# A change to a kernel

A Trainium2 kernel in raw Bass. Each change is traced through the code before it is run; then its result is given, and at the end why.

## The inputs

From the reference program:

~~~python
kernel_name = 'mk_gnn_preln_d2_gnn_r64_59b6d0'
~~~

The reference program's inputs, by name, type and shape:

~~~text
x: float32 [100000, 64]
src: int32 [50000]
dst: int32 [50000]
edge_attr_32: float32 [50000, 32]
L0_gnn_u: float32 [16, 1]
L0_gnn_W1: float32 [97, 128]
L0_gnn_b1: float32 [128]
L0_gnn_W2: float32 [128, 64]
L0_gnn_b2: float32 [64]
L1_gnn_W: float32 [64, 64]
L1_gnn_b: float32 [64]
~~~

## The kernel

This version passes the check below. Parts that the changes do not touch are left out, as marked.

~~~python
from contextlib import ExitStack
import concourse.bass as bass
from concourse import mybir
F32 = mybir.dt.float32
I32 = mybir.dt.int32
U32 = mybir.dt.uint32
BF16 = mybir.dt.bfloat16
F16 = mybir.dt.float16
ALU = mybir.AluOpType
ACT = mybir.ActivationFunctionType
AX = mybir.AxisListType
P = 128
N = 100000
E = 50000
FE = 32
D = 64
HID = 128
EPS = 1e-5
COLS = 512
POS = P * COLS
BT = 4
BLK = BT * P
BLOCKS = -(-E // BLK)
PAIRS = BLOCKS // 2
STEP = 1024
UNIT = 128
PER = 8
WP = 112
CONST = (125, 122)
# ... lines 30 to 35 stand in the diff
PAD = GROUPS * UNIT
DUMMY = STEP
ROWS = BLOCKS * STEP + DUMMY
# ... lines 39 to 44 left out
XRING = 8
HRING = 2
RRING = 4
# ... lines 48 to 64 stand in the diff
        def ps(name, shape):
            return ctx.enter_context(nc.psum_tensor(name, shape, F32))
        def sem(name):
            return ctx.enter_context(nc.semaphore(name))
        def several(name, k):
            return [sem(f"{name}_{b_}") for b_ in range(k)]
        def two(name):
            return several(name, 2)
        ident = sb("ident", [P, P])
        one = sb("one", [P, P])
        one_b = sb("one_b", [P, P], BF16)
        pos_i = sb("pos_i", [P, COLS], I32)
        pos_f = sb("pos_f", [P, COLS])
        next_pos = sb("next_pos", [P, COLS])
        low_i = sb("low_i", [P, COLS], I32)
        dummy_f = sb("dummy_f", [P, COLS])
        prow_i = sb("prow_i", [P, P], I32)
        flip = sb("flip", [P, 7, P])
        psign_i = sb("psign_i", [P, 1], I32)
# ... lines 84 to 92 stand in the diff
        limit_i = sb("limit_i", [1, GROUPS], I32)
        limit = sb("limit", [1, GROUPS])
        pad_rec = sb("pad_rec", [P, DUMMY // P * D])
# ... lines 96 to 102 left out
        b_bc = sb("b_bc", [P, D])
# ... lines 104 to 109 left out
        mask = [sb(f"mask{s}", [P, 1]) for s in range(2)]
# ... lines 111 to 128 left out
        side_out = sb("side_out", [P, 2])
        side_in = sb("side_in", [P, 2])
        row_f = sb("row_f", [1, P])
# ... lines 132 to 139 stand in the diff
        gi = [sb(f"gi{s}", [P, COLS], I32) for s in range(2)]
        share = sb("share", [P, COLS])
        sx = sb("sx", [P, COLS], I32)
        rn = [sb(f"rn{s}", [P, COLS]) for s in range(2)]
        low_node_i = sb("low_node_i", [P, 2], I32)
        low_node = sb("low_node", [P, 1])
        bound = sb("bound", [P, SPAN])
        bound_u = sb("bound_u", [P, SPAN])
# ... lines 148 to 154 stand in the diff
        start_row = [sb(f"start_row{s}", [1, GROUPS], I32) for s in range(2)]
        start_f = sb("start_f", [1, GROUPS])
        wrong = sb("wrong", [P, 6])
        wrong1 = sb("wrong1", [P, 1])
        fast = sb("fast", [1, 1], I32)
        xa = [sb(f"xa{b_}", [P, BT, D]) for b_ in range(XRING)]
        source_i = sb("source_i", [P, BT], I32)
        stage_i = sb("stage_i", [P, BT], I32)
        c_rows = [sb(f"c_rows{b_}", [96, 2 * BLK]) for b_ in range(2)]
# ... lines 164 to 174 stand in the diff
        mv = [sb(f"mv{b_}", [P, BT, 2]) for b_ in range(2)]
        sd = [sb(f"sd{b_}", [P, BT]) for b_ in range(2)]
        rstd = [sb(f"rstd{b_}", [P, BT]) for b_ in range(2)]
        nmr = [sb(f"nmr{b_}", [P, BT]) for b_ in range(2)]
        hn = [sb(f"hn{b_}", [P, BT, D]) for b_ in range(2)]
        agg = [sb(f"agg{b_}", [P, 2 * P]) for b_ in range(2)]
        whole = sb("whole", [P, BT, D])
        part = sb("part", [P, BT, D])
        gagg = sb("gagg", [D + 1, BLK])
        p_g = [ps(f"p_g{b_}", [P, BLK]) for b_ in range(2)]
        p_z = [ps(f"p_z{b_}", [P, BLK]) for b_ in range(2)]
        p_m = [ps(f"p_m{b_}", [P, BLK]) for b_ in range(2)]
# ... lines 187 to 193 left out
        s_pool = sem("pool_step")
# ... lines 195 to 207 left out
        s_base = sem("starts_summed")
# ... lines 209 to 212 left out
        s_tail = sem("tail_filled")
# ... lines 214 to 222 left out
        s_wts = sem("weights_ready")
        pool_blocks = sem("pool_blocks")
        pe_blocks = sem("pe_blocks")
# ... lines 226 to 237 stand in the diff
        d_in = [two(f"dense_in{s}") for s in range(2)]
        d_out = [several(f"dense_out{s}", ORING) for s in range(2)]
        stat_ok, var_ok, sd_ok, rstd_ok = sem("stat_ok"), sem("var_ok"), sem("sd_ok"), sem("rstd_ok")
# ... lines 241 to 264 left out
        def win_count(k):
            return sum(16 * PER // (2 if j < BLOCKS else 1) for j in range(k % WRING, k + 1, WRING))
        def delta(k):
            side, n = divmod(k, BLOCKS)
            return p_d[side][n % len(p_d[side])][:, 0:BT * D].rearrange("p (t d) -> p t d", d=D)
        high_half = [t[:, :, :].rearrange("p t d -> p (t d)").bitcast(BF16).rearrange("p (t d w) -> p t d w", t=BT, w=2)[:, :, :, 1] for t in rest]
        rec_words, win_words = [words(t) for t in rec], [words(t) for t in win]
        def rows_of(table, side, k):
            at = table[STEP * 2 * k:STEP * (2 * k + 2), :]
            if side == 0:
                return at.rearrange("(b p t) d -> p b (t d)", b=2, p=P)
            return at.rearrange("(s p) d -> p s d", p=P)
        def looped_rows(table, m):
            return table[bass.ds(STEP * m, STEP), :].rearrange("(q p t) d -> p q (t d)", p=P, t=2)
        def buf_rows(tile, b_=0):
            return tile[:, b_, :].rearrange("p (q r) -> p q r", q=4)
        def pair_rows(tile, side):
            if side == 0:
# ... lines 283 to 289 stand in the diff
            sp.wait_ge(s_pad, 1)
            full = HALF_E // COLS
            for h in range(2):
# ... lines 293 to 296 left out
            for to, of in ((0, 0), (1, 2), (2, 1)):
                sp.dma_start(w1_s[FE * to:FE * (to + 1), :], W1[FE * of:FE * (of + 1), :]).then_inc(s_w, 16)
# ... lines 299 to 305 left out
            sp.dma_start(b_bc[:, :], b.partition_broadcast(P)).then_inc(s_w, 16)
# ... lines 307 to 309 left out
            for t, a in ((dn_i, dst), (ds_i, src)):
                sp.dma_start(t[0:full, :], as_rows(a[0:full * COLS])).then_inc(s_dstl, 16)
                sp.dma_start(t[full:full + 1, 0:E - full * COLS], as_row(a[full * COLS:E])).then_inc(s_dstl, 16)
            sp.dma_start(pair[0:full - 1, :], as_rows(dst[COLS - 1:COLS - 1 + (full - 1) * COLS])[:, 0:2]).then_inc(s_dstl, 16)
# ... lines 314 to 320 stand in the diff
                sp.wait_ge(s_row, nth)
                sp.dma_start(as_rows(rows_src[r]), tile[:, :]).then_inc(s_rw, 16)
            store_row(0, tm, 1)
# ... lines 324 to 326 left out
            def windows(side, m):
                g = BLOCKS * side + m
                starts = start_row[side][0:1, PER * m:PER * (m + 1) if side == 0 else PER * m + PER // 2]
                _, at = nc.values_load_multi_w_load_instructions(starts, engines=[mybir.EngineType.SP], min_val=0, max_val=E,
                                                                 skip_runtime_bounds_check_because="each start is a count of rows, lowered to its limit on the chip")
                for n in range(AHEAD + 1) if m == 0 else [min(m + AHEAD, BLOCKS - 1)]:
                    stored = BLOCKS * side + n
                    sp.wait_ge(rec_out[stored % RRING], 16 * (stored // RRING + 1))
                if g >= WRING:
                    sp.wait_ge(expanded, g - WRING + 1)
                for q in range(PER // 2):
                    if side == 0:
# ... lines 339 to 345 stand in the diff
                if side == 0 and k == PAIRS - 1:
                    sp.dma_start(din[k % 2][:, 0, :], x[STEP * 2 * k:STEP * (2 * k + 1), :].rearrange("(p t) d -> p (t d)", p=P)).then_inc(d_in[side][k % 2], 16)
                    sp.dma_start(din[k % 2][0:(N - STEP * (2 * k + 1)) // 8, 1, :], x[STEP * (2 * k + 1):N, :].rearrange("(p t) d -> p (t d)", t=8)).then_inc(d_in[side][k % 2], 16)
# ... lines 349 to 353 left out
            for k in range(2):
                for r in range(3):
                    sp.dma_start(c_rows[k][FE * r:FE * (r + 1), :],
                                 rows_src[r, 2 * BLK * k:2 * BLK * (k + 1)].partition_broadcast(FE)).then_inc(rows_in[k], 16)
            for n in range(BLOCKS + SRC_PUT + 2):
                if n == SRC_WIN:
                    sp.wait_ge(s_preset, WRING)
                    sp.wait_ge(s_tail, 64)
                    sp.wait_ge(s_start, 1)
                if (n - SRC_HOT) % 2 == 0 and valid(n - SRC_HOT):
                    load_dense(0, (n - SRC_HOT) // 2, x)
                if valid(n - SRC_WIN):
                    windows(0, n - SRC_WIN)
                if (n - SRC_PUT) % 2 == 0 and valid(n - SRC_PUT):
                    store_dense(0, (n - SRC_PUT) // 2, T)
            for b_ in range(ORING):
                sp.wait_ge(d_out[0][b_], 16 * ((PAIRS - 1 - b_) // ORING + 1))
# ... lines 371 to 376 stand in the diff
                    if (n - DST_HOT) % 2 == 0 and valid(n - DST_HOT):
                        load_dense(1, (n - DST_HOT) // 2, T)
                    if (n - DST_PUT) % 2 == 0 and valid(n - DST_PUT):
                        store_dense(1, (n - DST_PUT) // 2, out)
                for b_ in range(ORING):
                    sp.wait_ge(d_out[1][b_], 16 * ((PAIRS - 1 - b_) // ORING + 1))
            with sp.Else():
                def dense(side, table, to):
                    def step(n):
# ... lines 386 to 392 left out
                        sp.dma_start(looped_rows(to, n), buf_rows(dout[0])).then_inc(g_dense_out[side], 16)
# ... lines 394 to 398 left out
                def load_records(side):
                    with nc.sync.Fori(0, BLOCKS) as n:
                        if side == 0:
                            sp.dma_start(rec[0][:, :, :].rearrange("p t r -> p (t r)"),
                                         recs[side][bass.ds(BLK * n, BLK), :].rearrange("(p t) r -> p (t r)", t=BT)).then_inc(g_row_in[side], 16)
                        else:
                            sp.dma_start(rec[0][:, :, 0:D], recs[side][bass.ds(BLK * n, BLK), 0:D].rearrange("(p t) d -> p t d", t=BT)).then_inc(g_row_in[side], 16)
                        sp.wait_ge(g_sent[side], 16 * BT * (n + 1))
                        sp.sem_inc(sp_steps, 1)
                for slot in range(RRING):
                    sp.wait_ge(rec_out[slot], 16 * ((BLOCKS - 1 - slot) // RRING + 1))
# ... lines 410 to 422 left out
                with nc.sync.Fori(0, BLOCKS) as n:
                    sp.dma_start(c_rows[0][0:D, 0:BLK], rows_dst[0, bass.ds(BLK * n, BLK)].partition_broadcast(D)).then_inc(g_c, 16)
                    sp.wait_ge(g_rec, n + 1)
                    sp.dma_start(recs[1][bass.ds(BLK * n, BLK), 0:D].rearrange("(p t) d -> p t d", t=BT), whole[:, :, :]).then_inc(g_stored, 16)
# ... lines 427 to 430 left out
        def _(pool):
            g = nc.gpsimd
            step = [0]
            def link(ins):
                step[0] += 1
                ins.then_inc(s_pool, 1)
                pool.wait_ge(s_pool, step[0])
            link(g.iota(pos_i[:, :], [[1, COLS]], base=0, channel_multiplier=COLS))
            link(g.iota(psign_i[:, :], [[1, 1]], base=0, channel_multiplier=1))
            link(g.iota(prow_i[:, :], [[1, P]], base=0, channel_multiplier=0))
            for m in range(7):
                g.iota(flip[:, m, :].bitcast(I32), [[2 ** (6 - m), P]], base=64, channel_multiplier=0).then_inc(s_flip, 1)
            pool.wait_ge(s_flip, 7)
            link(g.memset(dn_i[:, :], PAD))
            g.memset(ds_i[:, :], 0).then_inc(s_dpad, 1)
            pool.wait_ge(s_dpad, 1)
# ... lines 447 to 452 stand in the diff
            link(g.tensor_copy(limit[:, :], limit_i[:, :]))
            link(g.iota(base_i[:, :], [[1, GROUPS]], base=0, channel_multiplier=0))
            link(g.tensor_copy(group_of[:, :], base_i[:, :]))
            link(g.tensor_scalar(span_f[:, :], prow_i[:, 0:SPAN], 0.5, None, ALU.add))
# ... lines 457 to 460 left out
            link(g.memset(pad_rec[:, :], -1.0))
            link(g.memset(gagg[D:D + 1, :], 1.0))
            link(g.memset(wd[:, :, :], 0.0))
            for t in rec:
                link(g.memset(t[:, :, :], 0.0))
            link(g.memset(ident[:, :], 0.0))
            link(g.memset(less[:, 0:1], 0.0))
            g.affine_select(out=ident[:, :], in_=ident[:, :], compare_op=ALU.not_equal, fill=1.0, base=0,
                                 pattern=[[-1, P]], channel_multiplier=1).then_inc(s_const, 1)
# ... lines 470 to 475 left out
            g.tensor_copy(ds_f[:, :], ds_i[:, :]).then_inc(s_dplane, 1)
            pool.wait_ge(s_dplane, 1)
            pool.wait_ge(s_bound, 1)
            for k in range(SPAN):
                link(g.tensor_scalar(above[:, k, :], group_of[:, :], bound_u[:, k:k + 1], None, ALU.is_gt))
            pool.wait_ge(s_signs, SPAN)
            link(g.tensor_scalar(less[:, 1:SPAN + 1], signs[:, :], 0.5, COLS / 2, ALU.mult, ALU.add))
            g.tensor_tensor(in_group[:, :], less[:, 1:SPAN + 1], less[:, 0:SPAN], ALU.subtract).then_inc(s_above, 1)
            pool.wait_ge(s_near, 1)
            link(g.tensor_tensor(over2[:, :], limit[:, :], start_f[:, :], ALU.subtract))
            link(g.tensor_scalar(over[:, :], over2[:, :], 0.0, None, ALU.max))
            link(g.tensor_tensor(over[:, :], limit[:, :], over[:, :], ALU.subtract))
            link(g.tensor_copy(start_row[1][:, :], over[:, :]))
            link(g.tensor_scalar(over2[:, :], over2[:, :], 0.0, None, ALU.is_lt))
            link(g.tensor_tensor(over[:, 0:LAST], start_f[:, 1:LAST + 1], start_f[:, 0:LAST], ALU.subtract))
# ... lines 491 to 501 stand in the diff
                pool.wait_ge(s_preset, r + 1)
            def gather_attr(n):
                if n >= XRING:
                    pool.wait_ge(turned, n - XRING + 1)
                for t in range(BT):
                    g.indirect_dma_start(
                        out=xa[n % XRING][:, t, 0:FE], out_offset=None, in_=edge_attr,
                        in_offset=bass.IndirectOffsetOnAxis(ap=gi[0][:, BT * n + t:BT * n + t + 1], axis=0)).then_inc(gathered[n % XRING], 16)
            def gather_x(n):
                k = BLOCKS + n
                if n < XRING:
                    pool.wait_ge(turned, k - XRING + 1)
                else:
                    pool.wait_ge(h_ok, n - XRING + 1)
                for t in range(BT):
                    g.indirect_dma_start(
                        out=xa[k % XRING][:, t, :], out_offset=None, in_=T,
                        in_offset=bass.IndirectOffsetOnAxis(ap=gi[1][:, BT * n + t:BT * n + t + 1], axis=0)).then_inc(gathered[k % XRING], 16)
# ... lines 520 to 525 stand in the diff
                pool.wait_ge(table_ok, 1)
                for n in range(BLOCKS):
                    gather_x(n)
            with pool.Else():
                def scatter(side, table):
                    with g.Fori(0, BLOCKS) as n:
                        pool.wait_ge(g_row_ok[side], n + 1)
                        pool.sem_inc(pool_blocks, 1)
                        for t in range(BT):
                            g.indirect_dma_start(
                                out=table, out_offset=bass.IndirectOffsetOnAxis(ap=stage_i[:, t:t + 1], axis=0),
# ... lines 537 to 539 left out
                with g.Fori(0, BLOCKS) as n:
                    pool.wait_ge(g_edge, n + 1)
                    pool.sem_inc(pool_blocks, 1)
                    for t in range(BT):
                        g.indirect_dma_start(
                            out=source_i[:, t:t + 1], out_offset=None, in_=src.rearrange("(e a) -> e a", a=1),
                            in_offset=bass.IndirectOffsetOnAxis(ap=stage_i[:, t:t + 1], axis=0)).then_inc(g_source, 16)
                    pool.wait_ge(g_source, 16 * BT * (n + 1))
                    pool.sem_inc(pool_blocks, 1)
                    for t in range(BT):
                        g.indirect_dma_start(
                            out=xa[0][:, t, :], out_offset=None, in_=T,
                            in_offset=bass.IndirectOffsetOnAxis(ap=source_i[:, t:t + 1], axis=0)).then_inc(g_x, 16)
                scatter(1, out)
        @block.scalar
        def _(act):
# ... lines 556 to 572 left out
            act.wait_ge(s_base, 1)
# ... lines 574 to 577 left out
            def scale_attr(n):
                act.wait_ge(gathered[n % XRING], 16 * BT * (n // XRING + 1))
                for t in range(BT):
                    last = s.activation(xa[n % XRING][:, t, FE:2 * FE], xa[n % XRING][:, t, 0:FE], ACT.Copy,
                                        scale=share[:, BT * n + t:BT * n + t + 1])
                last.then_inc(scaled, 1)
            def upper_windows(m):
                g = BLOCKS + m
                starts = start_row[1][0:1, PER * m + PER // 2:PER * (m + 1)]
                _, at = nc.values_load_multi_w_load_instructions(starts, engines=[mybir.EngineType.Activation], min_val=0, max_val=E,
                                                                 skip_runtime_bounds_check_because="each start is a count of rows, lowered to its limit on the chip")
                for n in range(AHEAD + 1) if m == 0 else [min(m + AHEAD, BLOCKS - 1)]:
                    stored = BLOCKS + n
# ... lines 591 to 597 stand in the diff
                    s.dma_start(c_rows[k % 2][FE * r:FE * (r + 1), :],
                                rows_src[r, 2 * BLK * k:2 * BLK * (k + 1)].partition_broadcast(FE)).then_inc(rows_in[k % 2], 16)
            def hidden(n):
                act.wait_ge(z_ok, n + 1)
                if n >= 2:
                    act.wait_ge(m_ok, n - 1)
                s.activation(hid[n % 2][:, :].rearrange("p (t n) -> p n t", n=P), p_z[n % 2][:, :].rearrange("p (n t) -> p n t", t=BT),
                             ACT.Relu, bias=bias_z[:, :]).then_inc(hid_ok, 1)
            def upper(k):
                act.wait_ge(m_ok, k + 1)
                if k >= RRING:
                    act.wait_ge(rec_out[k % RRING], 16 * (k // RRING))
                s.copy(rec_words[k % RRING][:, :, 0:D], delta(k)).then_inc(upper_ok, 1)
            def middle(side, n):
                k = BLOCKS * side + n
# ... lines 613 to 623 stand in the diff
            from_columns(gi[0], p_t).then_inc(s_gi, 1)
            act.wait_ge(s_bound, 2)
            count_below(nodef)
# ... lines 627 to 631 left out
            from_columns(rn[0], p_g[1])
# ... lines 633 to 635 left out
            for n in range(BLOCKS + SRC_REC):
                if valid(n - 1):
                    hidden(n - 1)
                if n % 2 == 0 and n >= 2 and valid(n + 2):
                    load_rows((n + 2) // 2)
                if valid(n + 2):
                    scale_attr(n + 2)
                if n == 3:
                    act.wait_ge(s_base, 2)
                    for h, row in enumerate(p_s[0]):
                        last = s.copy(start_f[:, 400 * h:400 * (h + 1)], row[0:1, 0:400])
                    last.then_inc(s_near, 1)
                if valid(n - SRC_REC):
                    middle(0, n - SRC_REC)
# ... lines 650 to 656 stand in the diff
            def normalize(n):
                k = BLOCKS + n
                act.wait_ge(norm_ok, n + 1)
                if n >= 2:
                    act.wait_ge(ht_ok, n - 1)
                for t in range(BT):
                    last = s.activation(hn[n % 2][:, t, :], xa[k % XRING][:, t, :], ACT.Relu,
                                        bias=nmr[n % 2][:, t:t + 1], scale=rstd[n % 2][:, t:t + 1])
                last.then_inc(h_ok, 1)
            def take_turned(n):
                act.wait_ge(ht_ok, n + 1)
                if n >= 2:
                    act.wait_ge(m_ok, BLOCKS + n - 1)
                s.copy(agg[n % 2][:, :], p_g[n % 2][:, 0:2 * P]).then_inc(hts_ok, 1)
            act.wait_ge(s_fast, 1)
            with act.If(act.value_load(fast[0:1, 0:1], min_val=0, max_val=1)):
                for n in range(BLOCKS + DST_WIN):
                    if valid(n - 1):
                        normalize(n - 1)
                    if valid(n):
# ... lines 677 to 688 stand in the diff
                with s.Fori(0, BLOCKS) as n:
                    act.wait_ge(g_var, n + 1)
                    s.activation(sd[0][:, :], mv[0][:, :, 1], ACT.Sqrt, bias=eps_t[:, :]).then_inc(g_sd, 1)
# ... lines 692 to 697 left out
        def _(dve):
            step = [0]
            v = nc.vector
            def link(ins):
                step[0] += 1
                ins.then_inc(s_v, 1)
                dve.wait_ge(s_v, step[0])
# ... lines 705 to 715 left out
            def row_of_empty():
                dve.wait_ge(s_w, 192)
                link(v.scalar_tensor_tensor(bias_z[:, :], w1u[:, :], u_s[:, 0:1], b1_s[:, :], ALU.mult, ALU.add))
                v.tensor_scalar(r0[:, :], bias_z[:, :].to_broadcast([P, P]), 0.0, None, ALU.max).then_inc(s_r0, 1)
# ... lines 720 to 752 left out
            def bounds(first_node_i):
# ... lines 754 to 756 left out
                v.tensor_scalar(bound[:, :], bound_u[:, :], float(UNIT), UNIT / 2 - 0.5, ALU.mult, ALU.add).then_inc(s_bound, 1)
            def rows_above():
                for k in range(SPAN):
                    v.tensor_scalar(above[:, k, :], group_of[:, :], bound_u[:, k:k + 1], None, ALU.is_gt)
                dve.wait_ge(s_signs, SPAN * 2)
                link(v.tensor_scalar(less[:, 1:SPAN + 1], signs[:, :], 0.5, COLS / 2, ALU.mult, ALU.add))
                v.tensor_tensor(in_group[:, :], less[:, 1:SPAN + 1], less[:, 0:SPAN], ALU.subtract).then_inc(s_above, 1)
# ... lines 764 to 820 left out
            def sort(to_turn, turned_by, beside=lambda t: None):
# ... lines 822 to 839 left out
                def exchange_halves(d, of=None, half_of=None, last=False, turned_next=False):
# ... lines 841 to 848 left out
                    first, _ = pairs(first_b, d)
                    apart, _ = pairs(apart_b, d)
                    v.tensor_tensor(first, lo, hi, ALU.is_ge)
                    step[0] += 1
                    v.tensor_tensor(apart, hlo, hhi, ALU.subtract).then_inc(s_v, 1)
# ... lines 854 to 893 left out
            def decode(side):
                link(v.tensor_scalar(srcs_i[:, :], sorted_in[:, :].bitcast(I32), 2 ** LOW - 1, None, ALU.bitwise_and))
                link(v.scalar_tensor_tensor(gidx_f[:, :], half_a[:, :], float(HALF_E), srcs_i[:, :], ALU.mult, ALU.add))
                v.tensor_scalar(gidx_f[:, :], gidx_f[:, :], float(E - 1), None, ALU.min).then_inc(s_tt[side], 1)
# ... lines 898 to 907 left out
            def prepare(side, ka, kb):
# ... lines 909 to 911 left out
                v.tensor_tensor(tm[:, 0:1], nodef[:, 0:1], side_in[:, 0:1], ALU.is_equal).then_inc(s_row, 1)
                dve.wait_ge(s_row, 1 + 3 * side)
                if side == 0:
# ... lines 915 to 918 left out
                    v.tensor_scalar(td[:, :], td[:, :], BIG, None, ALU.mult).then_inc(s_row, 1)
# ... lines 920 to 925 left out
                if side == 0:
# ... lines 927 to 932 left out
                    v.tensor_scalar(hb[:, :], ha[:, :], -1.0, 1.0, ALU.mult, ALU.add).then_inc(s_row, 1)
# ... lines 934 to 952 left out
            def scans(n):
# ... lines 954 to 960 left out
                f, c, at = feats[n % 2], c_rows[n // 2 % 2], BLK * (n % 2)
                first = carry[:, 0:1] if n == 0 else feats[(n - 1) % 2][:, BLK - 1:BLK]
                v.tensor_tensor_scan(f[0:64, :], c[0:64, at:at + BLK], p_g[n % 2][0:64, :], first[0:64],
                                     ALU.mult, ALU.add)
                v.tensor_tensor_scan(f[64:96, :], c[64:96, at:at + BLK], p_g[n % 2][0:32, :], first[64:96],
                                     ALU.min, ALU.max).then_inc(feats_ok, 1)
            def remainder(k):
                dve.wait_ge(upper_ok, k + 1)
                if k >= 2:
                    dve.wait_ge(middle_ok, k - 1)
                v.tensor_tensor(rest[k % 2][:, :, :], delta(k), rec_words[k % RRING][:, :, 0:D], ALU.subtract).then_inc(rest_ok, 1)
# ... lines 972 to 1000 stand in the diff
                v.tensor_tensor(hot[0:WP, :, 2, :].rearrange("p q (n i) -> p q n i", i=2),
                                nodes[:, UNIT // 2:UNIT, :].unsqueeze(1).to_broadcast([WP, loads, UNIT // 2, 2]),
                                near[:, :, 1, :].unsqueeze(2).to_broadcast([WP, loads, UNIT // 2, 2]), ALU.is_equal).then_inc(hot_ok, 1)
            def add_dense(side, m):
                k, pair_, b_ = BLOCKS * side + m, m // 2, m % 2
                dve.wait_ge(expanded, k + 1)
                if b_ == 0:
# ... lines 1008 to 1010 left out
                to = p_e[side][m % len(p_e[side])]
                if side == 0:
                    ins = v.tensor_tensor(dout[pair_ % ORING][:, b_, :], to[:, :], din[pair_ % 2][:, b_, :], ALU.add)
                else:
                    ins = v.scalar_tensor_tensor(dout[pair_ % ORING][:, b_, :], to[:, :], 0.0, din[pair_ % 2][:, b_, :], ALU.max, ALU.add)
                ins.then_inc(added, 1)
            for n in range(BLOCKS + SRC_ADD):
                if valid(n):
                    scans(n)
# ... lines 1020 to 1030 stand in the diff
                    rows_above()
                if n == 3:
                    group_starts()
                    v.reduce_sum(wrong1[:, :], wrong[:, :], AX.X).then_inc(s_wrong, 1)
                if n == 5:
                    dve.wait_ge(s_wsum, 1)
                    v.tensor_scalar(fast[:, :], p_u[0:1, COLS - 1:COLS], 0.0, None, ALU.is_equal).then_inc(s_fast, 1)
# ... lines 1038 to 1040 left out
            with dve.If(dve.value_load(fast[0:1, 0:1], min_val=0, max_val=1)):
                def moments(n):
                    k = BLOCKS + n
                    dve.wait_ge(gathered[k % XRING], 16 * BT * (k // XRING + 1))
                    for t in range(BT):
                        last = v.bn_stats(stat[n % 2][:, t, :], xa[k % XRING][:, t, :])
# ... lines 1047 to 1051 left out
                def norm(n):
# ... lines 1053 to 1056 left out
                    dve.wait_ge(rstd_ok, n + 1)
                    v.scalar_tensor_tensor(nmr[n % 2][:, :], mv[n % 2][:, :, 0], -1.0, rstd[n % 2][:, :],
                                           ALU.mult, ALU.mult).then_inc(norm_ok, 1)
# ... lines 1060 to 1075 stand in the diff
                step[0] = links
                dve.wait_ge(s_col, 2)
                def dense(side, row):
                    def step(n, parts=1):
                        dve.wait_ge(g_dense_in[side], 16 * (n + parts))
                        v.tensor_tensor(dout[0][:, 0, :].rearrange("p (q d) -> p q d", d=D),
                                        din[0][:, 0, :].rearrange("p (q d) -> p q d", d=D),
                                        row[:, :].unsqueeze(1).to_broadcast([P, 2 * BT, D]), ALU.add).then_inc(g_dense_ok[side], 1)
# ... lines 1084 to 1088 left out
                def stage_rows(side):
                    with v.Fori(0, BLOCKS) as n:
# ... lines 1091 to 1097 left out
                        v.tensor_copy(stage_i[:, :], sx[:, bass.ds(BT * n, BT)]).then_inc(g_row_ok[side], 1)
# ... lines 1099 to 1113 left out
                with v.Fori(0, BLOCKS) as n:
                    v.tensor_copy(stage_i[:, :], gi[1][:, bass.ds(BT * n, BT)]).then_inc(g_edge, 1)
# ... lines 1116 to 1127 left out
                    v.scalar_tensor_tensor(nmr[0][:, :], mv[0][:, :, 0], -1.0, rstd[0][:, :], ALU.mult, ALU.mult).then_inc(g_norm, 1)
# ... lines 1129 to 1131 left out
                    v.tensor_tensor_scan(gagg[0:D, :], c_rows[0][0:D, 0:BLK], p_g[0][0:D, :], carry[0:D, 0:1],
                                         ALU.mult, ALU.add).then_inc(g_agg, 1)
                    dve.wait_ge(g_agg, n + 1)
                    v.tensor_copy(carry[0:D, :], gagg[0:D, BLK - 1:BLK]).then_inc(g_carry, 1)
                    dve.wait_ge(g_y, n + 1)
                    v.scalar_tensor_tensor(whole[:, :, :], p_m[0][:, 0:BT * D].rearrange("p (t d) -> p t d", d=D), 0.0,
                                           relub[:, :].unsqueeze(1).to_broadcast([P, BT, D]),
                                           ALU.max, ALU.subtract).then_inc(g_rec, 1)
# ... lines 1140 to 1145 left out
        def _(pe):
            mm = nc.tensor.matmul
# ... lines 1148 to 1157 left out
            def sum_starts(side, nth):
# ... lines 1159 to 1163 left out
                last.then_inc(s_base, 1)
# ... lines 1165 to 1175 left out
            def between_turns(t):
                if t == 7:
                    sum_starts(1, 1)
                elif t == 5:
                    pe.wait_ge(s_r0, 1)
                    mm(p_g[0][:, 0:D], r0[:, :], w2_s[:, :], start=True, stop=True)
                    tr(p_g[1][:, 0:D], w_s[:, :], ident[0:D, 0:D]).then_inc(s_pw, 1)
            def index_turns(side):
# ... lines 1184 to 1187 left out
                mm(p_u[:, 259:260], shifted[:, 2:P + 2], side_out[:, 1:2], start=True, stop=True).then_inc(s_pt[side], 1)
# ... lines 1189 to 1191 left out
            tr(p_u[0:1, 0:P], rowmax[:, :], ident[:, :]).then_inc(s_pt[0], 1)
            pe.wait_ge(s_tt[0], 18)
            mm(p_u[:, 256:257], pmax[0:1, 0:P], one[0:1, 0:1], start=True, stop=True).then_inc(s_pt[0], 1)
# ... lines 1195 to 1212 left out
            def layer1(n):
# ... lines 1214 to 1217 left out
                mm(p_z[n % 2][:, :], w1_s[:, :], feats[n % 2][:, :], start=True, stop=True).then_inc(z_ok, 1)
            def layer2(n):
                pe.wait_ge(hid_ok, n + 1)
                if n >= 2:
                    pe.wait_ge(rest_ok, n - 1)
                mm(p_m[n % 2][:, 0:BT * D], one_b[0:3, :], nc3[0:3, :, :].rearrange("p q d -> p (q d)"), start=True, stop=False)
                for t in range(BT):
                    last = mm(p_m[n % 2][:, D * t:D * (t + 1)], hid[n % 2][:, P * t:P * (t + 1)], w2_s[:, :], start=False, stop=t == BT - 1)
                last.then_inc(m_ok, 1)
            def expand(side, m):
                k = BLOCKS * side + m
                ring = p_e[side]
                to = ring[m % len(ring)]
                if side == 1 or m >= 2:
                    pe.wait_ge(added, max(k - len(ring) + 1, BLOCKS * side))
                    if side == 0:
                        keep_busy(to)
# ... lines 1235 to 1250 stand in the diff
            turn_attr(0)
            for n in range(BLOCKS + SRC_EXP):
                if valid(n + 1):
# ... lines 1254 to 1256 left out
                if n == 5:
                    pe.wait_ge(s_wrong, 1)
                    mm(p_u[0:1, COLS - 1:COLS], wrong1[:, 0:1], one[:, 0:1], start=True, stop=True).then_inc(s_wsum, 1)
                if valid(n - SRC_EXP):
                    expand(0, n - SRC_EXP)
                if valid(n - 1):
                    layer2(n - 1)
                if valid(n):
                    layer1(n)
            pe.wait_ge(s_fast, 1)
            with pe.If(pe.value_load(fast[0:1, 0:1], min_val=0, max_val=1)):
                def turn_h(n):
# ... lines 1269 to 1271 left out
                    for h in range(2):
                        last = tr(p_g[n % 2][:, P * h:P * (h + 1)], hn[n % 2][:, 2 * h:2 * h + 2, :].rearrange("p t d -> p (t d)"), ident[:, :])
                    last.then_inc(ht_ok, 1)
# ... lines 1275 to 1281 stand in the diff
                    last.then_inc(m_ok, 1)
                for n in range(BLOCKS + DST_EXP):
                    if valid(n - DST_EXP):
                        expand(1, n - DST_EXP)
                    if valid(n - DST_CONV):
                        conv(n - DST_CONV)
                    if valid(n - 1):
# ... lines 1289 to 1322 left out
~~~

## The check

Each version is built for the chip and then run in the instruction-level simulator with its race detector on. The run must end, and the outputs must be finite and agree with the reference within bounds. A version can fail by a data race, a semaphore race, a deadlock, NaN or inf, wrong values, a read of memory that it has not written, or a refusal by the build. The simulator fills memory that was never written with NaN and refuses most reads of bytes that still belong to an earlier tile.

## Change 1, to the kernel above

~~~diff
--- before.py
+++ after.py
@@ -30,6 +30,8 @@
 AHEAD = 2
 REC = 98
 KEY = 96
+REC1 = 66
+KEY1 = 64
 GROUPS = 800
 SPAN = 12
 LAST = BLOCKS * PER
@@ -48,17 +50,18 @@
 WRING = 4
 ORING = 3
 SRC_REC, SRC_WIN, SRC_HOT, SRC_EXP, SRC_ADD, SRC_PUT = 2, 5, 7, 8, 9, 11
-DST_TAKE, DST_CONV, DST_UP, DST_REC, DST_WIN, DST_HOT, DST_EXP, DST_ADD, DST_PUT = 2, 3, 4, 5, 9, 11, 12, 13, 15
+DST_TAKE, DST_CONV, DST_REC, DST_WIN, DST_HOT, DST_EXP, DST_ADD, DST_PUT = 2, 3, 4, 8, 10, 11, 12, 14
 assert BLOCKS % 2 == 0 and N <= BLOCKS * STEP and PAD % STEP == 0
 assert HALF_E < 2 ** LOW and LOW_TOP < 255 * 256 and PAD + HIGH_ADD < 2 ** 17
 assert BT * REC <= DUMMY // P * D
+assert HRING * STEP + WRING * PER * REC1 <= SPAN * GROUPS // 2
 def valid(n):
     return 0 <= n < BLOCKS
 def build(nc, x, src, dst, edge_attr, u, W1, b1, W2, b2, W, b, out):
     T = nc.dram_tensor("node_table", [ROWS, D], F32).ap()
     rows_src = nc.dram_tensor("rows_src", [3, POS], F32).ap()
     rows_dst = nc.dram_tensor("rows_dst", [1, POS], F32).ap()
-    recs = [nc.dram_tensor(f"records{s}", [(BLOCKS + 1) * BLK, REC], F32).ap() for s in range(2)]
+    recs = [nc.dram_tensor(f"records{s}", [(BLOCKS + 1) * BLK, width], F32).ap() for s, width in enumerate((REC, REC1))]
     with ExitStack() as ctx:
         def sb(name, shape, dt=F32):
             return ctx.enter_context(nc.sbuf_tensor(name, shape, dt))
@@ -84,9 +87,10 @@
         psign = sb("psign", [P, 1])
         eps_t = sb("eps_t", [P, 1])
         shifted = sb("shifted", [P, P + 2])
-        node_i16 = sb("node_i16", [P, 2 * UNIT], I32)
         node_of = sb("node_of", [P, 2 * UNIT], BF16)
         base_i = sb("base_i", [P, GROUPS], I32)
+        node_i16 = base_i[:, 0:2 * UNIT]
+        block_node = sb("block_node", [P, STEP])
         base_f = sb("base_f", [P, GROUPS])
         group_of = sb("group_of", [P, GROUPS], F16)
         span_f = sb("span_f", [P, SPAN])
@@ -132,8 +136,6 @@
         rowmax = sb("rowmax", [P, 1])
         pmax = sb("pmax", [1, P + 1])
         carry_p = sb("carry_p", [P, 1])
-        dn_i = sb("dn_i", [P, COLS], I32)
-        ds_i = sb("ds_i", [P, COLS], I32)
         dn_f = sb("dn_f", [P, COLS])
         ds_f = sb("ds_f", [P, COLS])
         pair = sb("pair", [P, 2], I32)
@@ -148,7 +150,9 @@
         signs = sb("signs", [P, SPAN])
         less = sb("less", [P, SPAN + 1])
         in_group = sb("in_group", [P, SPAN], F16)
-        above = sb("above", [P, SPAN, GROUPS], F16)
+        shared = sb("shared", [P, SPAN * GROUPS], F16)
+        above = shared[:, :].rearrange("p (k g) -> p k g", g=GROUPS)
+        shared_f = shared[:, :].bitcast(F32)
         sign_out = sb("sign_out", [P, COLS])
         over = sb("over", [1, GROUPS])
         over2 = sb("over2", [1, GROUPS])
@@ -164,11 +168,15 @@
         feats = [sb(f"feats{b_}", [96, BLK]) for b_ in range(2)]
         carry = sb("carry", [96, 1])
         hid = [sb(f"hid{b_}", [P, BLK]) for b_ in range(2)]
+        dn_i, ds_i = hid[0][:, :].bitcast(I32), hid[1][:, :].bitcast(I32)
         rec = [sb(f"rec{b_}", [P, BT, REC]) for b_ in range(RRING)]
         win = [sb(f"win{b_}", [P, 8, REC]) for b_ in range(WRING)]
         rest = [sb(f"rest{b_}", [P, BT, D]) for b_ in range(2)]
         rel = [sb(f"rel{b_}", [P, 8, 2], BF16) for b_ in range(2)]
-        oneh = [[sb(f"oneh{s}_{b_}", [P, *shape, UNIT], BF16) for b_ in range(HRING)] for s, shape in enumerate(((PER // 2, 3), (PER,)))]
+        oneh = [sb(f"oneh{b_}", [P, PER // 2, 3, UNIT], BF16) for b_ in range(HRING)]
+        hot1 = [shared_f[:, STEP * b_:STEP * (b_ + 1)].rearrange("p (s n) -> p s n", n=UNIT) for b_ in range(HRING)]
+        win1 = [shared_f[:, HRING * STEP + PER * REC1 * b_:HRING * STEP + PER * REC1 * (b_ + 1)].rearrange("p (s r) -> p s r", r=REC1) for b_ in range(WRING)]
+        rec1 = [t[:, :, :].rearrange("p t r -> p (t r)")[:, 0:BT * REC1].rearrange("p (t r) -> p t r", r=REC1) for t in rec]
         din = [sb(f"din{b_}", [P, 2, BLK]) for b_ in range(2)]
         dout = [sb(f"dout{b_}", [P, 2, BLK]) for b_ in range(ORING)]
         stat = [sb(f"stat{b_}", [P, BT, 6]) for b_ in range(2)]
@@ -226,12 +234,14 @@
         sp_steps = sem("sp_steps")
         s_r0 = sem("r0_ready")
         s_preset = sem("windows_preset")
+        s_preset1 = sem("dst_windows_preset")
         s_start = sem("src_starts_ready")
         gathered = several("gathered", XRING)
         rows_in = two("rows_in")
         scaled, turned, scanned, feats_ok = sem("scaled"), sem("turned"), sem("scanned"), sem("feats_ok")
         z_ok, hid_ok, m_ok = sem("z_ok"), sem("hid_ok"), sem("m_ok")
         upper_ok, rest_ok, middle_ok, lower_ok = sem("upper_ok"), sem("rest_ok"), sem("middle_ok"), sem("lower_ok")
+        copied = sem("convolved_copied")
         rec_out = several("rec_out", RRING)
         win_in = several("win_in", WRING)
         rel_ok, hot_ok, expanded, added = sem("rel_ok"), sem("hot_ok"), sem("expanded"), sem("added")
@@ -283,7 +293,7 @@
                 return tile[:, :, :]
             return tile[:, :, :].rearrange("p b (s d) -> p (b s) d", d=D)
         left = N - (BLOCKS - 1) * STEP - 512
-        def rec_rows(side, n, width=REC):
+        def rec_rows(side, n):
             return recs[side][BLK * n:BLK * (n + 1), :].rearrange("(p t) r -> p (t r)", t=BT)
         @block.sync
         def _(sp):
@@ -314,7 +324,7 @@
             sp.dma_start(pair[full - 1:full, :], as_row(dst[full * COLS - 1:full * COLS + 1])).then_inc(s_dstl, 16)
             sp.wait_ge(s_const, 1)
             for s in range(2):
-                sp.dma_start(recs[s][BLOCKS * BLK:, :].rearrange("(p t) r -> p (t r)", t=BT), pad_rec[:, 0:BT * REC]).then_inc(s_tail, 16)
+                sp.dma_start(recs[s][BLOCKS * BLK:, :].rearrange("(p t) r -> p (t r)", t=BT), pad_rec[:, 0:BT * (REC, REC1)[s]]).then_inc(s_tail, 16)
             for t in (T, out):
                 sp.dma_start(t[BLOCKS * STEP:ROWS, :].rearrange("(p c) d -> p (c d)", p=P), pad_rec[:, :]).then_inc(s_tail, 16)
             def store_row(r, tile, nth):
@@ -339,7 +349,7 @@
                         sp.dma_start(win[g % WRING][0:WP, 2 * q:2 * q + 2, :],
                                      recs[side][bass.ds(at[2 * q], 2 * WP), :].rearrange("(a p) r -> p a r", a=2)).then_inc(win_in[g % WRING], 16)
                     else:
-                        sp.dma_start(win[g % WRING][0:WP, q, :], recs[side][bass.ds(at[q], WP), :]).then_inc(win_in[g % WRING], 16)
+                        sp.dma_start(win1[g % WRING][0:WP, q, :], recs[side][bass.ds(at[q], WP), :]).then_inc(win_in[g % WRING], 16)
             def load_dense(side, k, table):
                 if k >= 2 or side == 1:
                     sp.wait_ge(added, BLOCKS * side + max(2 * k - 2, 0))
@@ -371,6 +381,7 @@
             sp.sem_inc(table_ok, 1)
             sp.wait_ge(s_fast, 1)
             with sp.If(sp.value_load(fast[0:1, 0:1], min_val=0, max_val=1)):
+                sp.wait_ge(s_preset1, WRING)
                 for n in range(BLOCKS + DST_PUT + 2):
                     if valid(n - DST_WIN):
                         windows(1, n - DST_WIN)
@@ -447,6 +458,8 @@
             pool.wait_ge(s_keys, 1)
             link(g.iota(node_i16[:, :], [[1, 2 * UNIT]], base=0, channel_multiplier=0))
             link(g.tensor_copy(node_of[:, :], node_i16[:, :]))
+            link(g.iota(block_node[:, :].bitcast(I32), [[1, STEP]], base=0, channel_multiplier=0))
+            link(g.tensor_copy(block_node[:, :], block_node[:, :].bitcast(I32)))
             link(g.iota(base_i[:, :], [[UNIT, GROUPS]], base=0, channel_multiplier=0))
             link(g.tensor_copy(base_f[:, :], base_i[:, :]))
             link(g.iota(limit_i[:, :], [[BLK, GROUPS // PER], [0, PER]], base=(AHEAD + 1) * BLK - 2 * WP, channel_multiplier=0))
@@ -491,11 +504,9 @@
             link(g.tensor_scalar(over[:, 0:LAST], over[:, 0:LAST], float(WP), None, ALU.is_gt))
             g.tensor_tensor(over[:, 0:LAST], over[:, 0:LAST], over2[:, 0:LAST], ALU.add).then_inc(s_rows1, 1)
             pool.wait_ge(s_wts, 1)
-            for t in oneh[0]:
+            for t in oneh:
                 link(g.memset(t[96:P, :, :, :], 0.0))
                 link(g.tensor_copy(t[96:P, :, 0:2, :], mask[0][96:P, 0:1].unsqueeze(2).unsqueeze(3).to_broadcast([P - 96, PER // 2, 2, UNIT])))
-            for t in oneh[1]:
-                link(g.tensor_copy(t[96:P, :, :], mask[1][96:P, 0:1].unsqueeze(2).to_broadcast([P - 96, PER, UNIT])))
             for r, (t, w) in enumerate(zip(win, win_words)):
                 link(g.memset(t[96:P, :, :], 0.0))
                 g.tensor_copy(w[96:P, :, 0:D], c3[1][96:P, :].unsqueeze(1).to_broadcast([P - 96, 8, D])).then_inc(s_preset, 1)
@@ -520,6 +531,14 @@
             pool.wait_ge(s_gi, 1)
             for n in range(BLOCKS):
                 gather_attr(n)
+            pool.wait_ge(s_base, 2)
+            for t in hot1:
+                link(g.tensor_copy(t[96:P, :, :], ident[96:P, P - 1:P].unsqueeze(2).to_broadcast([P - 96, PER, UNIT])))
+            for r, t in enumerate(win1):
+                link(g.memset(t[96:P, :, :], 0.0))
+                g.tensor_tensor(t[96:P, :, 0:D], b_bc[96:P, :].unsqueeze(1).to_broadcast([P - 96, PER, D]),
+                                ident[96:P, P - 1:P].unsqueeze(2).to_broadcast([P - 96, PER, D]), ALU.mult).then_inc(s_preset1, 1)
+                pool.wait_ge(s_preset1, r + 1)
             pool.wait_ge(s_fast, 1)
             with pool.If(pool.value_load(fast[0:1, 0:1], min_val=0, max_val=1)):
                 pool.wait_ge(s_dcols, 1)
@@ -591,7 +610,7 @@
                     act.wait_ge(rec_out[stored % RRING], 16 * (stored // RRING + 1))
                 act.wait_ge(expanded, g - WRING + 1)
                 for q in range(PER // 2):
-                    s.dma_start(win[g % WRING][0:WP, PER // 2 + q, :], recs[1][bass.ds(at[q], WP), :]).then_inc(win_in[g % WRING], 16)
+                    s.dma_start(win1[g % WRING][0:WP, PER // 2 + q, :], recs[1][bass.ds(at[q], WP), :]).then_inc(win_in[g % WRING], 16)
             def load_rows(k):
                 act.wait_ge(feats_ok, 2 * k - 2)
                 for r in range(3):
@@ -613,11 +632,20 @@
                 act.wait_ge(rest_ok, k + 1)
                 s.copy(rec[k % RRING][:, :, KEY], rn[side][:, BT * n:BT * (n + 1)])
                 s.copy(rec_words[k % RRING][:, :, D:2 * D], high_half[k % 2]).then_inc(middle_ok, 1)
-            def store_rec(side, n):
-                k = BLOCKS * side + n
-                act.wait_ge(middle_ok, k + 1)
-                act.wait_ge(lower_ok, k + 1)
-                s.dma_start(rec_rows(side, n), rec[k % RRING][:, :, :].rearrange("p t r -> p (t r)")).then_inc(rec_out[k % RRING], 16)
+            def store_rec(n):
+                act.wait_ge(middle_ok, n + 1)
+                act.wait_ge(lower_ok, n + 1)
+                s.dma_start(rec_rows(0, n), rec[n % RRING][:, :, :].rearrange("p t r -> p (t r)")).then_inc(rec_out[n % RRING], 16)
+            def convolved_record(n):
+                k = BLOCKS + n
+                act.wait_ge(m_ok, k + 1)
+                act.wait_ge(rec_out[k % RRING], 16 * (k // RRING))
+                s.copy(rec1[k % RRING][:, :, KEY1], rn[1][:, BT * n:BT * (n + 1)])
+                s.copy(rec1[k % RRING][:, :, 0:D], delta(k)).then_inc(copied, 1)
+            def store_convolved(n):
+                k = BLOCKS + n
+                act.wait_ge(copied, n + 1)
+                s.dma_start(rec_rows(1, n), rec1[k % RRING].rearrange("p t r -> p (t r)")).then_inc(rec_out[k % RRING], 16)
             def from_columns(to, of):
                 return s.copy(to[:, :].rearrange("c (n t) -> c t n", t=BT), of[:, :].rearrange("c (t n) -> c t n", n=P))
             act.wait_ge(s_pt[0], 15)
@@ -650,7 +678,7 @@
                 if valid(n - 1):
                     upper(n - 1)
                 if valid(n - SRC_REC):
-                    store_rec(0, n - SRC_REC)
+                    store_rec(n - SRC_REC)
             def deviation(n):
                 act.wait_ge(var_ok, n + 1)
                 s.activation(sd[n % 2][:, :], mv[n % 2][:, :, 1], ACT.Sqrt, bias=eps_t[:, :]).then_inc(sd_ok, 1)
@@ -677,12 +705,10 @@
                         deviation(n)
                     if valid(n - DST_TAKE):
                         take_turned(n - DST_TAKE)
-                    if valid(n - DST_UP):
-                        upper(BLOCKS + n - DST_UP)
                     if valid(n - DST_REC):
-                        middle(1, n - DST_REC)
+                        convolved_record(n - DST_REC)
                     if valid(n - DST_REC):
-                        store_rec(1, n - DST_REC)
+                        store_convolved(n - DST_REC)
                     if valid(n - DST_WIN):
                         upper_windows(n - DST_WIN)
             with act.Else():
@@ -972,29 +998,30 @@
             def lower(k):
                 dve.wait_ge(rest_ok, k + 1)
                 v.tensor_tensor(rec_words[k % RRING][:, :, 2 * D:3 * D], rest[k % 2][:, :, :], high_half[k % 2], ALU.subtract).then_inc(lower_ok, 1)
-            def relative(side, m):
-                k = BLOCKS * side + m
+            def relative(m):
+                k = m
                 dve.wait_ge(win_in[k % WRING], win_count(k))
-                if side == 1:
-                    v.tensor_tensor(rel[k % 2][0:WP, :, :], win[k % WRING][0:WP, :, KEY].unsqueeze(2).to_broadcast([WP, PER, 2]),
-                                    base_f[0:WP, PER * m:PER * (m + 1)].unsqueeze(2).to_broadcast([WP, PER, 2]), ALU.subtract).then_inc(rel_ok, 1)
-                    return
                 v.tensor_tensor(rel[k % 2][0:WP, :, :].rearrange("p (q a) i -> p q a i", a=2),
                                 win[k % WRING][0:WP, :, KEY].rearrange("p (q a) -> p q a", a=2).unsqueeze(3).to_broadcast([WP, PER // 2, 2, 2]),
                                 base_f[0:WP, PER * m:PER * (m + 1):2].unsqueeze(2).unsqueeze(3).to_broadcast([WP, PER // 2, 2, 2]),
                                 ALU.subtract).then_inc(rel_ok, 1)
-            def onehots(side, m):
-                k = BLOCKS * side + m
+            def onehots1(m):
+                k = BLOCKS + m
+                if m >= HRING:
+                    dve.wait_ge(expanded, k - HRING + 1)
+                else:
+                    dve.wait_ge(s_preset1, WRING)
+                dve.wait_ge(win_in[k % WRING], win_count(k))
+                v.scalar_tensor_tensor(hot1[m % HRING][0:WP, :, :], block_node[0:WP, :].rearrange("p (s n) -> p s n", n=UNIT), float(STEP * m),
+                                       win1[k % WRING][0:WP, :, KEY1].unsqueeze(2).to_broadcast([WP, PER, UNIT]),
+                                       ALU.add, ALU.is_equal).then_inc(hot_ok, 1)
+            def onehots(m):
+                k = m
                 if m >= HRING:
                     dve.wait_ge(expanded, k - HRING + 1)
                 dve.wait_ge(rel_ok, k + 1)
-                hot, near = oneh[side][m % HRING], rel[k % 2][0:WP, :, :].rearrange("p (q a) i -> p q a i", a=2)
+                hot, near = oneh[m % HRING], rel[k % 2][0:WP, :, :].rearrange("p (q a) i -> p q a i", a=2)
                 nodes, loads = node_of[0:WP, :].rearrange("p (n i) -> p n i", i=2), PER // 2
-                if side == 1:
-                    v.tensor_tensor(hot[0:WP, :, :].rearrange("p s (n i) -> p s n i", i=2),
-                                    nodes[:, 0:UNIT // 2, :].unsqueeze(1).to_broadcast([WP, PER, UNIT // 2, 2]),
-                                    rel[k % 2][0:WP, :, :].unsqueeze(2).to_broadcast([WP, PER, UNIT // 2, 2]), ALU.is_equal).then_inc(hot_ok, 1)
-                    return
                 v.tensor_tensor(hot[0:WP, :, 0:2, :].rearrange("p q s (n i) -> p q (s n) i", i=2),
                                 nodes.unsqueeze(1).to_broadcast([WP, loads, UNIT, 2]),
                                 near[:, :, 0, :].unsqueeze(2).to_broadcast([WP, loads, UNIT, 2]), ALU.is_equal)
@@ -1020,11 +1047,11 @@
                 if valid(n - SRC_ADD):
                     add_dense(0, n - SRC_ADD)
                 if valid(n - SRC_HOT):
-                    relative(0, n - SRC_HOT)
+                    relative(n - SRC_HOT)
                 if valid(n - SRC_REC):
                     remainder(n - SRC_REC)
                 if valid(n - SRC_HOT):
-                    onehots(0, n - SRC_HOT)
+                    onehots(n - SRC_HOT)
                 if valid(n - SRC_REC):
                     lower(n - SRC_REC)
                 if n == 1:
@@ -1060,16 +1087,10 @@
                 for n in range(BLOCKS + DST_ADD):
                     if valid(n):
                         moments(n)
-                    if valid(n - DST_HOT):
-                        relative(1, n - DST_HOT)
-                    if valid(n - DST_REC):
-                        remainder(BLOCKS + n - DST_REC)
                     if valid(n):
                         norm(n)
-                    if valid(n - DST_REC):
-                        lower(BLOCKS + n - DST_REC)
                     if valid(n - DST_HOT):
-                        onehots(1, n - DST_HOT)
+                        onehots1(n - DST_HOT)
                     if valid(n - DST_ADD):
                         add_dense(1, n - DST_ADD)
             with dve.Else():
@@ -1235,16 +1256,14 @@
                 pe.wait_ge(hot_ok, k + 1)
                 if side == 1:
                     for s in range(PER):
-                        for w in range(3):
-                            last = mm(to[:, D * s:D * (s + 1)], oneh[1][m % HRING][:, s, :], win_words[k % WRING][:, s, D * w:D * (w + 1)],
-                                      start=w == 0, stop=w == 2)
+                        last = mm(to[:, D * s:D * (s + 1)], hot1[m % HRING][:, s, :], win1[k % WRING][:, s, 0:D], start=True, stop=True)
                     last.then_inc(expanded, 1)
                     return
                 for q in range(PER // 2):
                     for t, parts in enumerate((((0, 0),), ((1, 0), (2, 1)))):
                         for j, (s, a) in enumerate(parts):
                             for w in range(3):
-                                last = mm(to[:, (2 * q + t) * D:(2 * q + t + 1) * D], oneh[side][m % HRING][:, q, s, :],
+                                last = mm(to[:, (2 * q + t) * D:(2 * q + t + 1) * D], oneh[m % HRING][:, q, s, :],
                                           win_words[k % WRING][:, 2 * q + a, D * w:D * (w + 1)],
                                           start=j == 0 and w == 0, stop=j == len(parts) - 1 and w == 2)
                 last.then_inc(expanded, 1)
@@ -1275,7 +1294,10 @@
                 def conv(n):
                     k = BLOCKS + n
                     pe.wait_ge(hts_ok, n + 1)
-                    pe.wait_ge(rest_ok, max(k - 2, BLOCKS))
+                    if n < 3:
+                        pe.wait_ge(rest_ok, BLOCKS)
+                    else:
+                        pe.wait_ge(copied, n - 2)
                     for h in range(2):
                         last = mm(p_d[1][n % 3][:, P * h:P * (h + 1)], agg[n % 2][:, P * h:P * (h + 1)], wd[:, :, :].rearrange("p t d -> p (t d)"),
                                   start=True, stop=True)
~~~

### Trace

**Step 1. Hunks.**
- Constants: REC1=66 and KEY1=64 added. DST_UP is dropped, and DST_WIN/HOT/EXP/ADD/PUT become 8/10/11/12/14.
- DRAM `recs[1]` is 66 wide.
- `node_i16` becomes `base_i[:, 0:256]`. `block_node` [128,1024] F32 is new.
- `dn_i`, `ds_i` become I32 views of `hid[0]`, `hid[1]`.
- `above` becomes a view of `shared`. `hot1` and `win1` are F32 views of the same bytes. `rec1` is a view of `rec`. `oneh` keeps side 0 only.
- Semaphores `s_preset1` and `copied` are new.
- The tail store uses the narrower width. SP and ACT windows write `win1`, and SP waits for `s_preset1`.
- Pool: builds `block_node`, presets `hot1` and `win1` after `s_base` 2, and drops the side 1 one-hot preset.
- ACT: `convolved_record` and `store_convolved` replace `upper`, `middle` and `store_rec` on side 1.
- DVE: `onehots1` replaces `relative`, `remainder`, `lower` and `onehots` on side 1.
- PE: one F32 matmul per unit, and `conv` waits on `copied`.

**Step 2. Extents of the shared buffer.** `shared` has 12*800=9600 F16, or 4800 F32. `hot1` takes 0..2047. `win1` takes 2048 + 4*8*66 = 4160. The new assert holds and slots do not overlap. SBUF use falls: 1024+4096+4096+4096 bytes go and 4096 come.

**Step 3. Is `above` dead when its bytes are reused?** Its writers are Pool (first count) and DVE `rows_above`, and its printed purpose is PE's two sums ending in `last.then_inc(s_base, 1)`. Pool does `pool.wait_ge(s_base, 2)` before the first `hot1` write. PE's second sum follows the DVE write it consumes, so that write is ordered too. The sum bodies are left out, but the count of two matches ACT's `act.wait_ge(s_base, 2)`. This wait cannot block: Pool has issued all gathers first, and PE posts 2 independently of side 1.

**Step 4. Who may touch `win1` partitions 96..111 before the preset?** Pool writes 96:128, while DMAs write 0:112. SP has `sp.wait_ge(s_preset1, WRING)`. ACT's `upper_windows` has no such wait. Its chain: `upper_windows(0)` comes at n=8, after `normalize(0)`, which needs `norm_ok`, which needs DVE `moments(0)`, which needs `gathered` from `gather_x(0)`. Pool issues that gather after `pool.wait_ge(s_preset1, r + 1)` with r=3. ACT is therefore ordered. For `hot1`, DVE waits on `s_preset1` at m=0 and 1; later trips follow in its queue.

**Step 5. Preset values.** `ident[96:P, 127]` is 1 at partition 127 only. `hot1` rows 112..126 are 0 and row 127 is 1. `win1` row 127 is `b_bc`, and rows 112..126 are 0*b. The product adds b once to each node. Is b the constant needed? `add_dense(1)` does max(to,0)+din. The fallback forms max(p_m,0) minus `relub` with a ones row in `gagg`, consistent with relu(agg W + b). The filling of `c3[1]` is left out. `b_bc` arrives under `s_w`; DVE waits for 192 before `s_r0`, which PE waits for between turns, ahead of the work Pool's waits depend on. Column 65 of `win1` 96.. is memset, and PE reads only 0:64.

**Step 6. One-hot arithmetic.** Slot s, column n: block_node = 128s+n, plus 1024m. Formerly key − 128(8m+s) was compared with n, the same equation. For m=97, 97*1024+1023=100351, exact in fp32. Operands are [112,8,128] with both inputs at partition 0, so no quadrant mismatch. `block_node` is converted in place, same width, each instruction linked. `node_i16` is copied to `node_of` under a link before `base_i` is rewritten.

**Step 7. Record slots.** k=98: slot 2, and `rec_out[2]` must reach 16*24; records 2,6..94 are 24. k=195: slot 3, 16*48; records 3..191 are 48. The old DVE accesses finish before `lower_ok`, hence before those stores. In `rec1`, KEY1 and 0:64 are written. Column 65 keeps older side 0 bytes: initialised, stored and loaded, but never computed on. The two ACT copies run in a strict FIFO, and the second carries `copied`; `store_convolved(n)` waits for n+1. DRAM and SBUF shapes are both [128,264].

**Step 8. PSUM reuse in `conv`.** Slot n%3. n=0..2 wait for `rest_ok` 98, which all side 0 remainders give. n=3 waits for `copied` 1, so record 0 is read. n=97 waits for 95, so record 94. This guards the bank exactly. No printed side 1 wait on `upper_ok`, `middle_ok`, `lower_ok` or `rel_ok` remains.

**Step 9. Window counts and slots.** Side 1 gives `win_count` 16*8 = 128 per window: four loads from SP and four from ACT. `win1` overwrite waits for `expanded` g−3, so the window four back is consumed; `hot1` waits for k−1, so m−2 is consumed. `hot_ok` rises once per block, matching PE's k+1. Records 0..2 are stored by ACT at n=6, and window 0 comes at n=8.

**Step 10. Could the shorter pipeline cycle?** Middle trip n=50. ACT record 46 needs `conv(46)` from PE trip 49. ACT window 42 needs expansion of 38 from PE trip 49, which needs one-hots of 38 from DVE trip 48. DVE one-hots of 40 need windows from trip 48 and expansion of 38. DVE `norm(50)` needs ACT's deviation 50, hence ACT trip 49, whose window 41 needs expansion 37 (PE trip 48). SP load of block 40 needs add of 37, DVE trip 49. SP store of blocks 36,37 needs the same trip. Everything points backwards. The last store trip is n=110, within range(114).

**Step 11. The matmuls.** Both operands are F32, K=128, M=128, N=64, eight outputs filling one bank. By the Trainium skill's PSUM page, `first_mm` clears bits, not data; each unit is a single matmul, so earlier columns survive. All 128 rows are defined: 0..111 by DVE and DMA, 112..127 by the preset.

**Step 12. `dn_i` and `ds_i` in `hid`.** 512 words each, same extent. `ds_i` is copied to `ds_f` by Pool before any gather, and `hidden(0)` needs `z_ok`, downstream of those gathers. The readers of `dn_i` are left out; `dn_f` exists for one of them, and the sort must finish before gathers can be indexed.

**Step 13. Weighing.** No printed line yields a fault. The riskiest new access is ACT's unguarded window DMA over the preset rows, closed by Pool's `pool.wait_ge(s_preset1, r + 1)` ahead of `gather_x`. What remains open is left-out readers of `dn_i`, `b_bc` and `oneh`. The forecast is a pass.

Verdict before the run: it passes the check (chance of passing: 83 in 100).

### Result

The version failed with a data race.

~~~text
RaceCondition: Serialization hazard (Pool instruction with Q7 core 6 reading SBUF partitions 96-111 then Pool instruction with Q7 core 0 reading SBUF partitions 96-111): the earlier instruction completes at semaphore $141 >= 832 and engine Pool has only waited for $141 >= 768 when the current instruction issues; two Q7 cores both reading, or both writing, the same 16 SBUF partitions at the same time can corrupt data and hang the Pool engine (seen on trn2 hardware). Make the Pool engine wait for the earlier instruction's completion before it issues the current one.
Earlier instruction:
I-8908 :  PL DMACopy out=[dt.float32@xa0_set+192:[[256, 128], [1, 32]]] in=[dt.float32@in_edge_attr_32_dram_set:[[32, 50000], [1, 32]], dt.int32@gi0_set+387:[[512, 128], [1, 1]], R[Pool_last_index_8906]] queue=qPoolDynamic mode=Copy oob_is_err=True cce_op=AluOpType.bypass single_packet=False ant_dge_precooked=False  update:S[gathered_0]+=16
Current instruction:
I-8923 :  PL TensorCopy wait:S[starts_summed]>=2 out=[dt.float32@shared_set+460800:[[4800, 32], [1, 1024]]] in=[dt.float32@ident_set+12415:[[128, 32], [0, 8], [0, 128]]]  update:S[pool_step]++1
~~~

## Trying a fix

The message pairs the last gather of block 96 (`gi0` column 387 = 4*96+3) with the first `hot1` preset. `gathered[0]` counts 64 per block, so block 96, its 13th, ends at 832. Pool's last check is `turned` >= 90 at block 97, which covers block 88, hence 768. The gather reads partitions 96-111 with core 6. The `TensorCopy` starts at partition 96, so core 0 reads them. The change's preset after `gather_attr` set this off; `pool.wait_ge(s_base, 2)` orders only the `above` sums. Blocks 90 to 97 are all open, over eight semaphores, so waiting on `gathered[0]` alone falls short. One repair is to await every ring before the first preset. The preset cannot move ahead of the gathers without holding them back until `above` is dead. The later presets stand behind the same place.

~~~diff
--- before.py
+++ after.py
@@ -533,4 +533,6 @@
                 gather_attr(n)
             pool.wait_ge(s_base, 2)
+            for b_ in range(XRING):
+                pool.wait_ge(gathered[b_], 16 * BT * ((BLOCKS - 1 - b_) // XRING + 1))
             for t in hot1:
                 link(g.tensor_copy(t[96:P, :, :], ident[96:P, P - 1:P].unsqueeze(2).to_broadcast([P - 96, PER, UNIT])))
~~~

Rings 0 and 1 wait for 832, rings 2 to 7 for 768, exactly their side 0 totals. Every gather has then completed before the `ident` read, and each preset is already awaited before the next Pool instruction. All counted gathers are issued earlier and `gather_x` comes later, so neither a deadlock nor a racing increment should arise. No space is added. The remaining risk is a fault hidden in the aliased buffers or the side 1 pipeline. Chance of passing: 84 in 100.

The patched version passed the check.

The pass bears out the pairing that the message reports; the patched version was not run on a chip. The patch cures the fault. It gives up the overlap of the presets with the last attribute gathers; no part of the change is lost. A wait for `turned` to reach `BLOCKS` at the same place would likely also do, though the lines that raise it are left out.

## Why change 1 failed

The deciding rule is the message's: two Q7 cores must not both read, or both write, the same 16 partitions at once. For a compute instruction, and for the gather's indices here, cores are counted from the operand's start partition, and the byte ranges do not matter. The hazard is real on trn2, so a chip would be exposed too. The older `t[96:P, ...]` presets were protected by standing before the attribute gathers, with each awaited before the next Pool instruction.

The trace in hindsight. Step 3 states nothing false but missed the fault. It noted "Pool has issued all gathers first" and used this only to show that the wait cannot block. Issue was never separated from completion, and the neighbours of the new Pool instructions were not examined. Step 4 saw "Pool writes 96:128" and looked only at the DMAs into `win1` and at DVE's writes of `hot1`. Step 13 is false where it says that no printed line yields a fault, and its "riskiest new access" was not the one that failed.

The printed code showed it: `gi[0][:, BT * n + t:BT * n + t + 1]` starts at partition 0, the new operands start at 96, and no printed wait gives Pool the completion of the last eight blocks before the presets.

Step 2 also miscounts the space. The removals are 1024 bytes for `node_i16`, 4096 for `dn_i` and `ds_i` together, and 4096 for the two side 1 one-hot buffers. That is 9216 freed against 4096 for `block_node`; the trace counted 4096 once too often. The conclusion that use falls stands.

To carry over. When a Pool instruction is issued while earlier ones, indirect gathers included, may still be in flight, map each instruction's Q7 cores to partitions, for a compute instruction from its operand's start partition. Where two different cores would both read, or both write, the same 16 partitions, check that Pool waits for the full completion of the earlier instruction before it issues the later one, even where no bytes overlap.
